# A change to a kernel

A Trainium2 kernel in raw Bass. Each change is traced through the code before it is run; then its result is given, and at the end why.

## The inputs

The reference program's inputs, by name, type and shape:

~~~text
x: float32 [8, 256, 256]
cond_1024: float32 [8, 256]
ctx_1024: float32 [8, 77, 256]
mask_BxS2_bf1: bool [8, 77]
mask_SxS_bk0: bool [256, 256]
L0_xcond_adaLN_W: float32 [256, 2304]
L0_xcond_adaLN_b: float32 [2304]
L0_xcond_norm1_w: float32 [256]
L0_xcond_qkv_W: float32 [256, 768]
L0_xcond_attn_out_W: float32 [256, 256]
L0_xcond_normc_w: float32 [256]
L0_xcond_cq_W: float32 [256, 256]
L0_xcond_ck_W: float32 [256, 256]
L0_xcond_cv_W: float32 [256, 256]
L0_xcond_co_W: float32 [256, 256]
L0_xcond_norm2_w: float32 [256]
L0_xcond_mlp_W1: float32 [256, 1024]
L0_xcond_mlp_b1: float32 [1024]
L0_xcond_mlp_W2: float32 [1024, 256]
L0_xcond_mlp_b2: float32 [256]
L1_xcond_w_ada: float32 [256, 2304]
L1_xcond_b_ada: float32 [2304]
L1_xcond_w_qkv: float32 [256, 768]
L1_xcond_b_qkv: float32 [768]
L1_xcond_w_so: float32 [256, 256]
L1_xcond_b_so: float32 [256]
L1_xcond_w_q: float32 [256, 256]
L1_xcond_b_q: float32 [256]
L1_xcond_w_kv: float32 [256, 512]
L1_xcond_b_kv: float32 [512]
L1_xcond_w_co: float32 [256, 256]
L1_xcond_b_co: float32 [256]
L1_xcond_w_m1: float32 [256, 2048]
L1_xcond_b_m1: float32 [2048]
L1_xcond_w_m2: float32 [1024, 256]
L1_xcond_b_m2: float32 [256]
L2_xcond_W_mod: float32 [256, 1536]
L2_xcond_b_mod: float32 [1536]
L2_xcond_W_qkv: float32 [256, 768]
L2_xcond_b_qkv: float32 [768]
L2_xcond_W_proj: float32 [256, 256]
L2_xcond_b_proj: float32 [256]
L2_xcond_W_qc: float32 [256, 256]
L2_xcond_b_qc: float32 [256]
L2_xcond_W_kvc: float32 [256, 512]
L2_xcond_b_kvc: float32 [512]
L2_xcond_W_cproj: float32 [256, 256]
L2_xcond_b_cproj: float32 [256]
L2_xcond_W_mlp1: float32 [256, 1024]
L2_xcond_b_mlp1: float32 [1024]
L2_xcond_W_mlp2: float32 [1024, 256]
L2_xcond_b_mlp2: float32 [256]
L3_xcond_ln_gamma: float32 [256]
L3_xcond_ln_beta: float32 [256]
L3_xcond_Wq: float32 [256, 256]
L3_xcond_Wk: float32 [256, 256]
L3_xcond_Wv: float32 [256, 256]
L3_xcond_router_W: float32 [768, 3]
L3_xcond_router_b: float32 [3]
L3_xcond_e_w1: float32 [3, 768, 512]
L3_xcond_e_b1: float32 [3, 512]
L3_xcond_e_w2: float32 [3, 512, 256]
L3_xcond_e_b2: float32 [3, 256]
L3_xcond_gate_w1: float32 [768, 256]
L3_xcond_gate_b1: float32 [256]
L3_xcond_gate_w2: float32 [256, 256]
L3_xcond_gate_b2: float32 [256]
L3_xcond_out_w: float32 [256, 256]
L3_xcond_out_b: float32 [256]
~~~

## The kernel

This version passes the check below. Parts that the changes do not touch are left out, as marked.

~~~python
from contextlib import ExitStack
import concourse.bass as bass
from concourse import mybir
ALU = mybir.AluOpType
ACT = mybir.ActivationFunctionType
F32 = mybir.dt.float32
U8 = mybir.dt.uint8
I32 = mybir.dt.int32
AX_X = mybir.AxisListType.X
P = 128
B, S, D = 8, 256, 256
SC = 77
SCP = 96
H, HD = 16, 16
CT = D // P
QT = S // P
HPT = P // HD
PAIR = 2
TURNS = B // PAIR
HID = 4 * D
HT_N = HID // P
E_N, RH = 3, 512
M3 = E_N * RH // P + CT
NEG = -3.4028234663852886e38
TAKEN = -3.0e38
# ... lines 26 to 30 left out
SELF = {0: (2, 2), 1: (4, 1), 2: (2, 2)}
CROSS = (4, 1)
def groups(hg):
    return QT * H // hg
class Mark:
    def __init__(self, sem, per):
        self.sem, self.per, self.credit = sem, per, max(per)
    def base(self, l):
        return self.credit + TURNS * sum(self.per[:l])
    def of(self, l, i, k):
        return i * self.per[l] + (self.base(l) + k)
    def before(self, l, i, k):
        return i * self.per[l] + (self.base(l) - self.per[l] + k)
# ... lines 44 to 46 left out
def ends(l):
    a, c = NSELF[l] // 2, NCROSS // 2
    return [a, 2 * a, 2 * a + c, 2 * a + 2 * c]
def between(l):
    e = ends(l)
    at = {}
# ... lines 53 to 58 left out
def tail(l):
# ... lines 60 to 63 left out
    else:
        first[4:4] = [("T2", 1)]
    first[1:1] = [("OC", 1)]
    return first + [("MO", 0)] + [(x, 1) for x in m] + [("MO", 1)]
def projection_uses(l):
# ... lines 69 to 75 stand in the diff
    else:
        uses = both(("T0", "A"), ("VC", "A"))
        uses += both(("Q", "A")) + both(("S", "A")) + both(("PT", "A"))
        uses += both(("EV", "A")) + both(("RL", "A")) + both(("RT", "V"))
# ... lines 80 to 83 left out
NSELF = [PAIR * groups(SELF[l][0]) for l in range(3)]
NCROSS = PAIR * groups(CROSS[0])
NG = [n + NCROSS for n in NSELF] + [0]
USES = [projection_uses(l) for l in range(4)]
INDEX = [{(n, j): k for k, (n, j, _) in enumerate(u)} for u in USES]
# ... lines 89 to 94 stand in the diff
           ("L3_xcond_ln_gamma", 2), ("L3_xcond_ln_beta", 2), ("L3_xcond_e_b1", 12), ("L3_xcond_gate_b1", 2)]
ROW, NROW = {}, 0
for _n, _k in VECTORS:
# ... lines 98 to 100 left out
ROWS_IN = [sum(NPRE[:l + 1]) for l in range(3)]
PRE_MODS = 1 + ROWS_IN[2] + 3
PRE_RAW = PRE_MODS + 3
PRE_ALL = PRE_RAW + 3
# ... lines 105 to 111 stand in the diff
def padded(VP, j, t, n):
    return VP[0:n, j, t].rearrange("p h e (u d) -> p h (e u) d", d=HD)[:, :, 0:4:3, :]
def V3(VP, j):
    return VP[0:SCP, j, 0].rearrange("p h e w -> p (h e w)")[:, 0:D]
LINKS = {}
PRE_DVE_VAR = 2 * B + 1
PRE_DVE_CTX = PRE_DVE_VAR + 4 + B
def build(nc, a, out):
    A = lambda l, n: a[f"L{l}_xcond_{n}"]
    with ExitStack() as ctx:
        def sb(name, shape, dt=F32):
# ... lines 123 to 125 left out
        X = sb("X", [P, B, QT, D])
# ... lines 127 to 134 left out
        qT = sb("qT", [P, PAIR, CT, S])
        kT = sb("kT", [P, PAIR, CT, S])
# ... lines 137 to 139 left out
        ctxT = sb("ctxT", [P, CT, B * SC])
        ctxnT = sb("ctxnT", [P, CT, B * SC])
        kcT = sb("kcT", [P, CT, B * SC])
        cs = sb("cs", [P, PAIR, CT, SCP])
        mods = sb("mods", [P, 3, 12, B])
        cols = sb("cols", [P, PAIR, 12])
        vec = sb("vec", [P, NROW])
        bq = sb("bq", [P, 2, 4])
        ident = sb("ident", [P, P])
# ... lines 149 to 151 left out
        maskC = sb("maskC", [P, B, SC])
        maskCj = sb("maskCj", [P, PAIR, SC])
# ... lines 154 to 165 left out
        left2 = maskC[:, :, :].rearrange("p (n h) k -> p n h k", n=2)
        rden = sb("rden", [P, CT * S])
        sums = sb("sums", [P, PAIR, QT, H])
# ... lines 169 to 171 left out
        ve = sb("ve", [P, PAIR, QT])
        rstd = sb("rstd", [P, PAIR, QT])
        mhalf = sb("mhalf", [P, 8])
        anchor = gates[:, 0, 1, 0:M3 * B].rearrange("p (m b) -> p m b", b=B)
        anc = sb("anc", [P, PAIR, M3])
        ranchor = sb("ranchor", [E_N, B + 1])
        ranc = sb("ranc", [E_N, PAIR])
# ... lines 179 to 182 left out
        stage = probs[:, :, :].rearrange("p a b -> p (a b)")
        scratch = nc.dram_tensor("gate_rows", [3, B, 3 * D], F32, kind="Internal").ap()
        bank = [ctx.enter_context(nc.psum_tensor(f"bank{n}", [P, 512], F32)) for n in range(8)]
        pj, ps, pt, po, pn = bank[0:2], bank[2:4], bank[4:6], bank[6], bank[7]
# ... lines 187 to 193 left out
        s_pre_full = sem("prelude_bank_full")
        s_pre_empty = sem("prelude_bank_emptied_by_scalar")
# ... lines 196 to 204 left out
        def mark(name, per):
            m = Mark(sem(name), tuple(per))
            credited.append(m)
            return m
        full = mark("projection_bank_full", [len(u) for u in USES])
        emptied = {"A": mark("bank_emptied_by_scalar", COUNT["A"]), "V": mark("bank_emptied_by_vector", COUNT["V"])}
# ... lines 211 to 223 stand in the diff
        added = mark("residual_added", [6, 6, 6, 2])
        picked = mark("batch_columns_copied", [2, 2, 2, 2])
        gates_in = [mark(f"gates_landed{j}", [16, 16, 16, 0]) for j in range(PAIR)]
        keys_in = [mark(f"masked_keys_landed{j}", [256, 256, 256, 0]) for j in range(PAIR)]
# ... lines 228 to 241 left out
        def lay(buf, items):
            got, at = {}, 0
# ... lines 244 to 271 left out
        VC = lambda l, name: ROW[f"L{l}_xcond_{name}"]
# ... lines 273 to 279 left out
        def wait_taken(eng, l, i, name, j):
            k = INDEX[l][name, j]
            m = emptied[USES[l][k][2]]
            eng.wait_ge(m.sem, m.of(l, i, ORDER[l][k]))
        def wait_free(eng, l, i, name, j, *needs):
# ... lines 285 to 292 left out
            for owner, k_ in least.items():
                eng.wait_ge(emptied[owner].sem, emptied[owner].of(l, i, k_))
            return pj[k % 2]
        def bank_of(l, name, j):
            return pj[INDEX[l][name, j] % 2]
        def wait_group(eng, m, l, i, n, start=0):
            if n >= start:
                eng.wait_ge(m.sem, m.of(l, i, n - start + 1))
# ... lines 301 to 311 stand in the diff
            cross = n >= NSELF[l]
            hg, kts = CROSS if cross else SELF[l]
            g, per = n - NSELF[l] * cross, H // hg
            return cross, g // (QT * per), g // per % QT, g % per * hg, hg, kts, SCP if cross else kts * P, SCP if cross else P
        def layer_done(eng, l):
            eng.drain().then_inc(s_phase, 1)
            eng.wait_ge(s_phase, 5 * (l + 1))
# ... lines 319 to 325 left out
        def _(sp):
# ... lines 327 to 357 left out
            for l in range(4):
# ... lines 359 to 384 left out
                if l == 3:
                    with sp.Fori(0, TURNS) as i:
                        for j in range(PAIR):
                            sp.wait_ge(added.sem, added.of(3, i, j + 1))
                            sp.dma_start(out[bass.ds(i * PAIR + j, 1)].rearrange("o (t p) d -> p (o t) d", p=P),
                                         X[:, bass.ds(i * PAIR + j, 1)].rearrange("p o t d -> p (o t) d")).then_inc(s_out, 16)
                    sp.wait_ge(s_out, 16 * B)
                else:
                    sp.wait_ge(s_pre_empty, KEYS_IN[l])
                    with sp.Fori(0, TURNS) as i:
                        for j in range(PAIR):
                            sp.wait_ge(added.sem, added.before(l, i, 5 + j))
                            sp.dma_start(gates[:, j].rearrange("p g d -> p (g d)"),
# ... lines 398 to 404 stand in the diff
                                sp.dma_start(KM[HD * h:HD * (h + 1), j, :, h, :], kT[HD * h:HD * (h + 1), j, :, :]).then_inc(keys_in[j].sem, 16)
                        for j in range(PAIR):
                            wait_group(sp, scored, l, i, (j + 1) * NSELF[l] // 2 - 1)
                            for h in range(HPT):
                                sp.dma_start(KM[HD * h:HD * (h + 1), j, :, h, 0:SC],
                                             kcT[HD * h:HD * (h + 1), :, bass.ds((i * PAIR + j) * SC, SC)]).then_inc(keys_in[j].sem, 16)
# ... lines 411 to 413 left out
        def _(pool):
# ... lines 415 to 422 left out
            nc.gpsimd.memset(mhalf[:, :], -0.5).then_inc(s_pre_pool, 1)
# ... lines 424 to 426 left out
            nc.gpsimd.tensor_tensor(rden[0:SC, 16:24], rden[0:SC, 8:16], mhalf[0:SC, :], ALU.pow).then_inc(s_pre_pool, 1)
            pool.wait_ge(s_pre_full, PRE_MODS)
            pool.wait_ge(s_gates_out, 16 * 9)
            for j in range(PAIR):
# ... lines 431 to 461 stand in the diff
        def _(pe):
            uses = [0]
# ... lines 464 to 471 left out
            def mm(dst, pairs):
                for n, (x, y) in enumerate(pairs):
                    last = nc.tensor.matmul(dst, x, y, start=(n == 0), stop=(n == len(pairs) - 1))
                return last
# ... lines 476 to 492 left out
            for l in range(3):
# ... lines 494 to 496 left out
                at = 0
# ... lines 498 to 505 left out
            for norm in range(2):
# ... lines 507 to 509 left out
                for b0 in range(0, B, 3):
                    b_ = pre_bank()
                    for b in range(b0, min(b0 + 3, B)):
                        for c in range(CT):
                            at = (c * 3 + b - b0) * SC
# ... lines 515 to 518 left out
            def context_keys(l):
                src = ctxnT if l == 2 else ctxT
# ... lines 521 to 532 left out
            def channels_out(l, i, name, j, w, at, rhs, *needs, ks=CT):
                b_ = wait_free(pe, l, i, name, j, *needs)
# ... lines 535 to 544 stand in the diff
                x = lambda k: hT[:, j, k, :]
                o = lambda k: oT[:, j, k, :]
                if name == "VC":
                    pe.wait_ge(picked.sem, picked.of(l, i, j + 1))
                    b_ = wait_free(pe, l, i, "VC", j)
                    mm(b_[0:SCP, 0:D], [(cs[:, j, k, :], w["cv"][:, k, :]) for k in range(CT)]).then_inc(full.sem, 1)
                elif name in ("O", "OC"):
                    cross = name == "OC"
                    pe.wait_ge(normed.sem, normed.of(l, i, 2 * cross + j + 1))
# ... lines 554 to 556 left out
                elif name == "QC":
                    channels_out(l, i, "QC", j, w["cq"], 0, x, "T1")
# ... lines 559 to 565 stand in the diff
                    for half in range(2):
                        at = half * HID + m * P
                        last = mm(b_[:, half * S:(half + 1) * S], [(w["m1"][:, k, at:at + P], x(k)) for k in range(CT)])
# ... lines 569 to 571 left out
            def attentions(l, i):
                e = ends(l)
                for step in range(NG[l] + SUM_LAG):
                    if step < NG[l]:
                        n = step
# ... lines 577 to 583 stand in the diff
                        wait_group(pe, exped, l, i, n - 2)
                        for x in range(hg):
                            h = h0 + x
# ... lines 587 to 590 left out
                    if 0 <= step - 2 < NG[l]:
                        n = step - 2
                        cross, j, qt, h0, hg, kts, width, kp_ = parts(l, n)
                        if l == 1 and cross:
                            pe.wait_ge(chosen.sem, chosen.of(l, i, n - NSELF[l] + 1))
# ... lines 596 to 598 left out
                        for x in range(hg):
                            for k in range(kts):
                                at = (x * kts + k) * P
# ... lines 602 to 607 stand in the diff
                        if n in (0, *e):
                            k = 2 * cross + j
                            if k:
                                pe.wait_ge(normed.sem, normed.of(l, i, k))
# ... lines 612 to 622 stand in the diff
                            quad, c = h % HPT // 2, h // HPT
                            at = slice(c * S + qt * P, c * S + (qt + 1) * P)
# ... lines 625 to 631 left out
                    for name, j in between(l).get(step, ()):
                        use(l, i, name, j)
            for l in range(3):
                w = W[l]
                pe.wait_ge(s_w[l], LOADED[l])
                context_keys(l)
                with pe.Fori(0, TURNS) as i:
                    for j in range(PAIR):
# ... lines 640 to 647 stand in the diff
                        use(l, i, name, j)
                layer_done(pe, l + 1)
# ... lines 650 to 653 left out
            for m in range(M3):
                for k in range(CT):
                    lhs = W3["e1a"][:, m // 4, k, m % 4 * P:(m % 4 + 1) * P] if m < 4 * E_N else W3["g1a"][:, k, (m - 4 * E_N) * P:(m - 4 * E_N + 1) * P]
                    last = nc.tensor.matmul(b_[:, m * B:(m + 1) * B], lhs, cT[:, k, :], start=(k == 0), stop=(k == CT - 1))
            mm(b_[0:E_N, M3 * B:(M3 + 1) * B], [(W3["ra"][:, k, :], cT[:, k, :]) for k in range(CT)]).then_inc(s_pre_full, 1)
            with pe.Fori(0, TURNS) as i:
                for j in range(PAIR):
                    to_channels(l, i, j, 0)
                    pe.wait_ge(picked.sem, picked.of(l, i, j + 1))
                    b_ = wait_free(pe, l, i, "VC", j)
                    mm(b_[0:SCP, 0:D], [(cs[:, j, k, :], w["cv"][:, k, :]) for k in range(CT)]).then_inc(full.sem, 1)
                for j in range(PAIR):
                    channels_out(l, i, "Q", j, w["wq"], 0, lambda k: hT[:, j, k, :], "T0")
                for j in range(PAIR):
                    b_ = wait_free(pe, l, i, "S", j, "Q")
# ... lines 669 to 692 left out
                for j in range(PAIR):
                    for m in range(M3 // 2):
                        ws, at = (w["e1"][:, m // 2], m % 2 * 2 * P) if m < 2 * E_N else (w["g1"], 0)
# ... lines 696 to 712 left out
        def _(act):
# ... lines 714 to 784 left out
                last.then_inc(emptied["A"].sem, 1)
            def queries(l, i, j, cross):
                name = "QC" if cross else "Q"
                wait_full(act, l, i, name, j)
                b_ = bank_of(l, name, j)
                scale = SCALE3 if l == 3 else SCALE
                if l in (1, 2):
                    for c in range(CT):
                        bias = bq[:, l - 1, 2 * cross + c:2 * cross + c + 1]
                        last = ident_(qT[:, j, c, :], b_[:, c * S:(c + 1) * S], bias=bias, scale=scale)
                else:
                    last = nc.scalar.activation(qT[:, j].rearrange("p c s -> p (c s)"), b_[:, :], ACT.Copy, scale=scale)
                last.then_inc(emptied["A"].sem, 1)
            def use(l, i, name, j):
# ... lines 799 to 804 left out
                elif name[0] == "M" and name != "MO":
                    hid, m = hidden(j, l), int(name[1:])
                    wait_full(act, l, i, name, j)
                    b_ = bank_of(l, name, j)
                    if l == 1:
                        nc.scalar.activation(hid[:, m, :], b_[:, 0:S], ACT.Silu, bias=vec[:, B1[l] + m:B1[l] + m + 1]).then_inc(silu_done.sem, 1)
                    else:
                        for x in range(2):
                            k = 2 * m + x
# ... lines 814 to 821 stand in the diff
                        wait_group(act, summed, l, i, n - 4)
                        copy_(probsT[0:kp_, n % 4, :], pt[n % 2][0:kp_, :]).then_inc(copied[0].sem, 1)
                    if step < NG[l]:
                        n = step
                        cross, j, qt, h0, hg, kts, width, kp_ = parts(l, n)
                        wait_group(act, maxed, l, i, n)
                        wait_group(act, turned, l, i, n - 4)
                        keys_ = SC if cross else width
                        for x in range(hg):
                            acc = {} if l == 1 and cross else {"accum_out": sums[:, j, qt, h0 + x:h0 + x + 1]}
# ... lines 832 to 837 stand in the diff
                wait_full(act, l, i, "VC", j)
                b_ = bank_of(l, "VC", j)
# ... lines 840 to 843 left out
                last.then_inc(emptied["A"].sem, 1)
            for l in range(3):
                context_keys(l)
                with act.Fori(0, TURNS) as i:
                    for j in range(PAIR):
# ... lines 849 to 858 stand in the diff
                layer_done(act, l + 1)
            l = 3
# ... lines 861 to 863 left out
            nc.scalar.activation(ranchor[:, 0:B], b_[0:E_N, M3 * B:(M3 + 1) * B], ACT.Identity, bias=rb[:, 0:1]).then_inc(s_pre_empty, 1)
            with act.Fori(0, TURNS) as i:
# ... lines 866 to 876 left out
                    last.then_inc(emptied["A"].sem, 1)
# ... lines 878 to 892 left out
                for j in range(PAIR):
                    hid = hidden(j, l)
# ... lines 895 to 900 left out
                        last.then_inc(emptied["A"].sem, 1)
# ... lines 902 to 907 left out
                    copy_(hT[:, j].rearrange("p c s -> p (c s)"), bank_of(l, "RR", j)[:, :]).then_inc(emptied["A"].sem, 1)
        @block.vector
        def _(dve):
# ... lines 911 to 913 left out
            def link(ins):
                links[0] += 1
                ins.then_inc(dve_own.sem, 1)
            def settle():
                l, i = where
                dve.wait_ge(dve_own.sem, dve_own.of(l, i, links[0]))
# ... lines 920 to 954 left out
            def statistics(l, i, j, n):
                b = i * PAIR + j
                hold(dve)
                for t in range(QT):
                    link(nc.vector.bn_stats(stats[:, j, t, :], X[:, bass.ds(b, 1), t, :].rearrange("p o d -> p (o d)")))
                settle()
                hold(dve)
                for t in range(QT):
                    link(nc.vector.bn_aggr(mv[:, j, t, :], stats[:, j, t, :]))
                settle()
                nc.vector.tensor_scalar(ve[:, j, :], mv[:, j, :, 1], EPS[l], None, ALU.add).then_inc(var_ready.sem, 1)
            def normalise(l, i, j, n):
                b = i * PAIR + j
                dve.wait_ge(rstd_ready.sem, rstd_ready.of(l, i, 2 * n + j + 1))
                for t in range(QT):
                    last = nc.vector.tensor_scalar(xh[:, j, t, :], X[:, bass.ds(b, 1), t, :].rearrange("p o d -> p (o d)"),
                                                   mv[:, j, t, 0:1], rstd[:, j, t:t + 1], ALU.subtract, ALU.mult)
                last.then_inc(xh_ready.sem, 1)
            def residual(l, i, j, n, name):
# ... lines 974 to 983 left out
                if row is not None:
                    bb = brow[:, row, :].unsqueeze(1).to_broadcast([P, QT, D])
                    nc.vector.tensor_tensor(u, b_, bb, ALU.add).then_inc(emptied["V"].sem, 1)
                    wait_taken(dve, l, i, name, j)
                    if gate:
                        link(nc.vector.tensor_tensor(u, u, g, ALU.mult))
                        settle()
                else:
                    nc.vector.tensor_tensor(u, b_, g, ALU.mult).then_inc(emptied["V"].sem, 1)
# ... lines 993 to 1019 stand in the diff
                for c in range(CT):
                    last = nc.vector.tensor_scalar(kT[:, j, c, :], b_[:, c * S:(c + 1) * S], vec[:, BK[l] + c:BK[l] + c + 1], None, ALU.add)
                last.then_inc(emptied["V"].sem, 1)
            def values(l, i, j):
                wait_full(dve, l, i, "V0", j)
                b_ = bank_of(l, "V0", j)
                for t in range(QT):
                    last = nc.vector.tensor_copy(padded(VP, j, t, P), b_[:, t * D:(t + 1) * D].rearrange("p (h e d) -> p h e d", e=2, d=HD))
                last.then_inc(emptied["V"].sem, 1)
# ... lines 1029 to 1035 stand in the diff
                nc.vector.tensor_copy(o, rsum[:, :, :].unsqueeze(3).to_broadcast([P, QT, H, HD])).then_inc(spread.sem, 1)
            def heads_out(l, i, j, cross):
# ... lines 1038 to 1045 stand in the diff
                    rv = rden[:, :].rearrange("p (c s) -> p c s", c=CT)
                    link(nc.vector.tensor_tensor(ov[:, :, SHIFT:S], pv[:, :, 0:S - SHIFT], rv[:, :, 0:S - SHIFT], ALU.mult))
                    last = nc.vector.tensor_tensor(ov[:, :, 0:SHIFT], pv[:, :, S - SHIFT:S], rv[:, :, S - SHIFT:S], ALU.mult)
# ... lines 1049 to 1058 left out
            def maxima(l, i, n):
                cross, j, qt, h0, hg, kts, width, kp_ = parts(l, n)
# ... lines 1061 to 1088 left out
                else:
                    nc.vector.tensor_reduce(nmax[:, n % 4, 0:hg], sc, AX_X, ALU.max, negate=True).then_inc(maxed.sem, 1)
            def strike(l, i, n):
                cross, j, qt, h0, hg, kts, width, kp_ = parts(l, n)
# ... lines 1093 to 1101 stand in the diff
                    if step - SUM_LAG in e:
                        k = e.index(step - SUM_LAG)
                        heads_out(l, i, k % 2, k // 2)
                    if step < NG[l]:
# ... lines 1106 to 1112 stand in the diff
                        wait_group(dve, summed, l, i, n - 4)
                        nc.vector.tensor_copy(probsT[0:kp_, n % 4, :], pt[n % 2][0:kp_, :]).then_inc(copied[1].sem, 1)
                    if step in e:
                        k = e.index(step)
                        spread_sums(l, i, k % 2, k // 2)
                    for k in range(3):
                        n = k // 2
                        if step == e[k] + OUT_AT + RES_LAG:
                            residual(l, i, k % 2, n, "OC" if n else "O")
# ... lines 1122 to 1141 stand in the diff
                    for name, j in tail(l):
                        if name == "OC":
                            residual(l, i, 1, 1, "OC")
                            statistics(l, i, 1, 2)
                            normalise(l, i, 1, 2)
                        elif name == "MO":
# ... lines 1148 to 1173 stand in the diff
                    nc.vector.tensor_reduce(nmax[:, j, 0:QT], sc, AX_X, ALU.max, negate=True).then_inc(dve3.sem, 1)
                for j in range(PAIR):
                    wait_taken(dve, l, i, "S", j)
# ... lines 1177 to 1187 left out
                    nc.vector.tensor_tensor(rp[:, j, :, :], b_, nmax[:, 2 + j, 0:QT].unsqueeze(2).to_broadcast([P, QT, E_N]), ALU.subtract).then_inc(emptied["V"].sem, 1)
# ... lines 1189 to 1202 left out
                for j in range(PAIR):
                    for e in range(E_N):
# ... lines 1205 to 1208 left out
                        last.then_inc(emptied["V"].sem, 1)
                        wait_taken(dve, l, i, f"E{e}", j)
                for j in range(PAIR):
                    wait_full(dve, l, i, "GO", j)
# ... lines 1213 to 1218 stand in the diff
                    u = probs[:, j, :].rearrange("p (t d) -> p t d", t=QT)
                    dve.wait_ge(act3.sem, act3.of(l, i, 3 + j))
                    link(nc.vector.tensor_scalar(g, g, 1.0, 0.5, ALU.add, ALU.mult))
                    wait_full(dve, l, i, "OUT", j)
                    b_ = bank_of(l, "OUT", j)[:, :].rearrange("p (t d) -> p t d", t=QT)
                    nc.vector.tensor_tensor(u, b_, brow[:, 4, :].unsqueeze(1).to_broadcast([P, QT, D]), ALU.add).then_inc(emptied["V"].sem, 1)
                    settle()
                    wait_taken(dve, l, i, "OUT", j)
                    link(nc.vector.tensor_tensor(u, u, g, ALU.mult))
# ... lines 1228 to 1234 stand in the diff
    import concourse.bacc as bacc
    from concourse.bass_utils import run_bass_kernel_spmd as run
    nc = bacc.Bacc("TRN2", target_bir_lowering=False, num_devices=1)
# ... lines 1238 to 1252 left out
~~~

## The check

Each version is built for the chip and then run in the instruction-level simulator with its race detector on. The run must end, and the outputs must be finite and agree with the reference within bounds. A version can fail by a data race, a semaphore race, a deadlock, NaN or inf, wrong values, a read of memory that it has not written, or a refusal by the build. The simulator fills memory that was never written with NaN and refuses most reads of bytes that still belong to an earlier tile. The race detector takes semaphore waits and drains, with what follows from them, as order. Queue order serves between TensorE's matmuls and transposes, except in the row-tile case below; on another engine it does not order a compute instruction's write after an earlier compute instruction's read, whatever the distance. It also counts as data races, when nothing orders them, two engines on one PSUM bank and 32-partition quadrant, reads included; two matmuls from different row tiles of one tiling mode into one bank and quadrant; and two Pool instructions in which different Q7 cores both read or both write the same 16 partitions, the cores being counted from each operand's start partition. A wait on an engine's compute instruction covers its earlier compute instructions. Most reads of SBUF or PSUM bytes last written under another tensor's name are refused, padding included.

## Change 1, to the kernel above

~~~diff
--- before.py
+++ after.py
@@ -69,7 +69,7 @@
     both = lambda *names: [(n, j, o) for j in range(PAIR) for n, o in names]
     if l < 3:
         uses = both(("T0", "A"))
-        uses += both(("Q", "A"), ("K", "A" if l == 0 else "V"), ("V0", "V"))
+        uses += both(("K", "A" if l == 0 else "V"), ("Q", "A"), ("V0", "V"))
         owner = {"VC": "A", "O": "V", "T1": "A", "QC": "A", "OC": "V", "T2": "A", "MO": "V"}
         rest = [x for step in sorted(between(l)) for x in between(l)[step]] + tail(l)
         uses += [(n, j, owner.get(n, "V" if l == 1 else "A")) for n, j in rest]
@@ -89,6 +89,8 @@
 ORDER = [[sum(x[2] == u[k][2] for x in u[:k + 1]) for k in range(len(u))] for u in USES]
 COUNT = {o: [sum(x[2] == o for x in u) for u in USES] for o in "AV"}
 NLN = (3, 3, 3, 1)
+def by_vector(l, n):
+    return n % 2 == 1 and not (l == 1 and n >= NSELF[l])
 VECTORS = [("L0_xcond_norm1_w", 2), ("L0_xcond_normc_w", 2), ("L0_xcond_norm2_w", 2), ("L0_xcond_mlp_b1", 8),
            ("L1_xcond_b_qkv", 6), ("L1_xcond_b_q", 2), ("L1_xcond_b_kv", 4), ("L1_xcond_b_m1", 16),
            ("L2_xcond_b_qkv", 6), ("L2_xcond_b_qc", 2), ("L2_xcond_b_kvc", 4), ("L2_xcond_b_mlp1", 8),
@@ -105,7 +107,8 @@
 KEY_BANKS = CT * ((B * SC + 511) // 512)
 KEYS_IN = [PRE_ALL - ROWS_IN[2] + (l + 1) * KEY_BANKS for l in range(4)]
 PRE_LOADS = 2 + len(VECTORS) + 3 + 6
-DVE_LINKS = (174, 316, 40, 32)
+FIRST = 8
+DVE_LINKS = (170, 296, 36, 32)
 def mod_rows(KM, l):
     n = (0, 9 * D, 18 * D, 24 * D)
     return KM[0:B].rearrange("p j c h s -> p (j c h s)")[:, n[l]:n[l + 1]]
@@ -211,13 +214,15 @@
         var_ready = mark("variance_ready", [2 * n for n in NLN])
         rstd_ready = mark("rstd_ready", [2 * n for n in NLN])
         xh_ready = mark("tokens_normalised", [2 * n for n in NLN])
-        rope_ready = mark("rope_done", [2, 0, 0, 0])
+        rope_ready = mark("rope_done", [4, 0, 0, 0])
         scored = mark("scores_ready", NG)
         maxed = mark("max_ready", NG)
         exped = mark("exp_ready", NG)
         chosen = mark("topk_applied", [0, NCROSS, 0, 0])
         turned = mark("probs_transposed", NG)
-        copied = [mark(f"probsT_copied_{n}", [g // 2 for g in NG]) for n in ("scalar", "vector")]
+        copied = [mark(f"probsT_copied_{n}", [sum(by_vector(l, g) == (n == "vector") for g in range(NG[l])) for l in range(4)]) for n in ("scalar", "vector")]
+        sums_turned = mark("denominators_transposed", [4, 4, 4, 0])
+        sums_copied = mark("denominators_copied", [4, 4, 4, 0])
         spread = mark("denominators_spread", [4, 4, 4, 0])
         summed = mark("values_summed", NG)
         normed = mark("heads_normalised", [4, 4, 4, 0])
@@ -301,11 +306,10 @@
             else:
                 eng.wait_ge(m.sem, m.before(l, i, m.per[l] + n - start + 1))
         def wait_copied(eng, l, i, n):
-            m = copied[n % 2]
-            if n >= 0:
-                eng.wait_ge(m.sem, m.of(l, i, n // 2 + 1))
-            else:
-                eng.wait_ge(m.sem, m.before(l, i, m.per[l] + (n // 2) + 1))
+            g = n % NG[l]
+            m = copied[by_vector(l, g)]
+            k = sum(by_vector(l, x) == by_vector(l, g) for x in range(g + 1))
+            eng.wait_ge(m.sem, m.of(l, i, k) if n >= 0 else m.before(l, i, k))
         def hold(eng):
             eng.sem_inc(s_held[eng is vector_engine[0]], 1)
         def parts(l, n):
@@ -398,7 +402,7 @@
                                          scratch[l, bass.ds(i * PAIR + j, 1), :].to_broadcast([P, 3 * D])).then_inc(gates_in[j].sem, 16)
                         for j in range(PAIR):
                             if l == 0:
-                                sp.wait_ge(rope_ready.sem, rope_ready.of(l, i, j + 1))
+                                sp.wait_ge(rope_ready.sem, rope_ready.of(l, i, 2 * j + 1))
                             else:
                                 wait_taken(sp, l, i, "K", j)
                             for h in range(HPT):
@@ -431,31 +435,42 @@
                 nc.gpsimd.memset(KM[:, j].rearrange("p c h s -> p (c h s)"), 0.0).then_inc(s_const, 1)
             pool.drain().then_inc(s_phase, 1)
             pool.wait_ge(s_phase, 5)
+            def inverse(l, i, k):
+                pool.wait_ge(var_ready.sem, var_ready.of(l, i, k + 1))
+                nc.gpsimd.tensor_tensor(rstd[:, k % 2, :], ve[:, k % 2, :], mhalf[:, 0:QT], ALU.pow).then_inc(rstd_ready.sem, 1)
+            def pick(l, i, j):
+                b = i * PAIR + j
+                if l < 3:
+                    last = emptied["A"]
+                    k = INDEX[l]["T2", j]
+                    pool.wait_ge(last.sem, last.before(l, i, ORDER[l][k]))
+                    if l == 0:
+                        nc.gpsimd.tensor_copy(maskCj[:, j, :], maskC[:, bass.ds(b, 1), :].rearrange("p o k -> p (o k)"))
+                    nc.gpsimd.tensor_copy(cols[:, j, :], mods[:, l, :, bass.ds(b, 1)].rearrange("p c o -> p (c o)"))
+                else:
+                    pool.wait_ge(added.sem, added.before(l, i, j + 1))
+                    nc.gpsimd.tensor_copy(anc[:, j, :], anchor[:, :, bass.ds(b, 1)].rearrange("p c o -> p (c o)"))
+                    nc.gpsimd.tensor_copy(ranc[:, j:j + 1], ranchor[:, bass.ds(b, 1)])
+                    nc.gpsimd.tensor_copy(kT[:, j, :, 0:SC], kcT[:, :, bass.ds(b * SC, SC)])
+                src = ctxnT if l == 2 else ctxT
+                nc.gpsimd.tensor_copy(cs[:, j, :, 0:SC], src[:, :, bass.ds(b * SC, SC)]).then_inc(picked.sem, 1)
+            def turn(l, i, more):
+                for j in range(PAIR):
+                    pick(l, i, j)
+                for k in range(2, 2 * NLN[l]):
+                    inverse(l, i, k)
+                if more:
+                    for k in range(PAIR):
+                        inverse(l, i + 1, k)
             for l in range(4):
+                for k in range(PAIR):
+                    inverse(l, 0, k)
                 pool.wait_ge(s_pre_empty, KEYS_IN[l] + (l == 3))
                 if l == 3:
                     pool.wait_ge(s_mask, 1)
-                with pool.Fori(0, TURNS) as i:
-                    src = ctxnT if l == 2 else ctxT
-                    for j in range(PAIR):
-                        b = i * PAIR + j
-                        if l < 3:
-                            last = emptied["A"]
-                            k = INDEX[l]["T2", j]
-                            pool.wait_ge(last.sem, last.before(l, i, ORDER[l][k]))
-                            if l == 0:
-                                nc.gpsimd.tensor_copy(maskCj[:, j, :], maskC[:, bass.ds(b, 1), :].rearrange("p o k -> p (o k)"))
-                            nc.gpsimd.tensor_copy(cols[:, j, :], mods[:, l, :, bass.ds(b, 1)].rearrange("p c o -> p (c o)"))
-                        else:
-                            pool.wait_ge(added.sem, added.before(l, i, j + 1))
-                            nc.gpsimd.tensor_copy(anc[:, j, :], anchor[:, :, bass.ds(b, 1)].rearrange("p c o -> p (c o)"))
-                            nc.gpsimd.tensor_copy(ranc[:, j:j + 1], ranchor[:, bass.ds(b, 1)])
-                            nc.gpsimd.tensor_copy(kT[:, j, :, 0:SC], kcT[:, :, bass.ds(b * SC, SC)])
-                        nc.gpsimd.tensor_copy(cs[:, j, :, 0:SC], src[:, :, bass.ds(b * SC, SC)]).then_inc(picked.sem, 1)
-                    for n in range(NLN[l]):
-                        for j in range(PAIR):
-                            pool.wait_ge(var_ready.sem, var_ready.of(l, i, 2 * n + j + 1))
-                            nc.gpsimd.tensor_tensor(rstd[:, j, :], ve[:, j, :], mhalf[:, 0:QT], ALU.pow).then_inc(rstd_ready.sem, 1)
+                with pool.Fori(0, TURNS - 1) as i:
+                    turn(l, i, True)
+                turn(l, TURNS - 1, False)
                 if l < 3:
                     layer_done(pool, l + 1)
         @block.tensor
@@ -535,10 +550,13 @@
                 for c in range(2):
                     last = mm(b_[:, c * S:(c + 1) * S], [(w[:, k, at + c * P:at + (c + 1) * P], rhs(k)) for k in range(ks)])
                 last.then_inc(full.sem, 1)
-            def tokens_out(l, i, name, j, w, at, lhs, *needs, ks=CT):
+            def tokens_out(l, i, name, j, w, at, lhs, *needs, ks=CT, late=None):
                 b_ = wait_free(pe, l, i, name, j, *needs)
                 for t in range(QT):
-                    last = mm(b_[:, t * D:(t + 1) * D], [(lhs(k)[:, t * P:(t + 1) * P], w[:, k, at:at + D]) for k in range(ks)])
+                    for k in range(ks):
+                        if late and t == 0 and k == ks - 2:
+                            wait_taken(pe, l, i, late, j)
+                        last = nc.tensor.matmul(b_[:, t * D:(t + 1) * D], lhs(k)[:, t * P:(t + 1) * P], w[:, k, at:at + D], start=(k == 0), stop=(k == ks - 1))
                 last.then_inc(full.sem, 1)
             def use(l, i, name, j):
                 w = W[l]
@@ -559,7 +577,7 @@
                 elif name == "MO":
                     hid = hidden(j, l)
                     last = HT_N - 1 if l == 1 else HT_N // 2 - 1
-                    tokens_out(l, i, "MO", j, w["m2"], 0, lambda k: hid[:, k, :], f"M{last}", ks=HT_N)
+                    tokens_out(l, i, "MO", j, w["m2"], 0, lambda k: hid[:, k, :], f"M{last - (2 if l == 1 else 1)}", ks=HT_N, late=f"M{last}")
                 elif l == 1:
                     m = int(name[1:])
                     b_ = wait_free(pe, l, i, name, j, "T2")
@@ -577,7 +595,7 @@
                         cross, j, qt, h0, hg, kts, width, kp_ = parts(l, n)
                         if n in (0, *e):
                             if l == 0 and not cross:
-                                pe.wait_ge(rope_ready.sem, rope_ready.of(l, i, j + 1))
+                                pe.wait_ge(rope_ready.sem, rope_ready.of(l, i, 2 * j + 2))
                             else:
                                 wait_taken(pe, l, i, "QC" if cross else "Q", j)
                             pe.wait_ge(keys_in[j].sem, keys_in[j].of(l, i, 256 if cross else 128))
@@ -602,6 +620,13 @@
                                 keys_ = SC if cross else P
                                 last = nc.tensor.transpose(pt[n % 2][0:keys_, at:at + P], probs[:, n % 4, x * width + k * P:x * width + k * P + keys_], ident[:, :])
                         last.then_inc(turned.sem, 1)
+                    if step - 2 in e:
+                        k = e.index(step - 2)
+                        pe.wait_ge(spread.sem, spread.of(l, i, k + 1))
+                        for t in range(QT):
+                            for c in range(CT):
+                                last = nc.tensor.transpose(pn[:, c * S + t * P:c * S + (t + 1) * P], rden[:, t * D + c * P:t * D + (c + 1) * P], ident[:, :])
+                        last.then_inc(sums_turned.sem, 1)
                     if 0 <= step - SUM_LAG < NG[l]:
                         n = step - SUM_LAG
                         cross, j, qt, h0, hg, kts, width, kp_ = parts(l, n)
@@ -612,11 +637,6 @@
                             else:
                                 pe.wait_ge(normed.sem, normed.before(l, i, 4))
                             wait_taken(pe, l, i, "VC" if cross else "V0", j)
-                        if n + 1 in e:
-                            pe.wait_ge(spread.sem, spread.of(l, i, 2 * cross + j + 1))
-                            for t in range(QT):
-                                for c in range(CT):
-                                    nc.tensor.transpose(pn[:, c * S + t * P:c * S + (t + 1) * P], rden[:, t * D + c * P:t * D + (c + 1) * P], ident[:, :])
                         wait_copied(pe, l, i, n)
                         for x in range(0, hg, 2):
                             h = h0 + x
@@ -640,8 +660,8 @@
                         to_channels(l, i, j, 0)
                     for j in range(PAIR):
                         x = lambda k: hT[:, j, k, :]
-                        channels_out(l, i, "Q", j, w["qkv"], 0, x, "T0")
-                        channels_out(l, i, "K", j, w["qkv"], D, x)
+                        channels_out(l, i, "K", j, w["qkv"], D, x, "T0")
+                        channels_out(l, i, "Q", j, w["qkv"], 0, x)
                         tokens_out(l, i, "V0", j, w["qkv"], 2 * D, x)
                     attentions(l, i)
                     for name, j in tail(l):
@@ -814,8 +834,9 @@
                             last = nc.scalar.activation(hid[:, k, :], b_[:, x * S:(x + 1) * S], ACT.Gelu_apprx_tanh, bias=vec[:, B1[l] + k:B1[l] + k + 1])
                         last.then_inc(emptied["A"].sem, 1)
             def attentions(l, i):
+                e = ends(l)
                 for step in range(NG[l] + SUM_LAG):
-                    if 0 <= step - 2 < NG[l] and step % 2 == 0:
+                    if 0 <= step - 2 < NG[l] and not by_vector(l, step - 2):
                         n = step - 2
                         kp_ = parts(l, n)[-1]
                         wait_group(act, turned, l, i, n)
@@ -832,6 +853,10 @@
                             last = nc.scalar.activation(probs[:, n % 4, x * width:x * width + keys_], ps[n % 2][:, x * width:x * width + keys_],
                                                         ACT.Exp, bias=nmax[:, n % 4, x:x + 1], **acc)
                         last.then_inc(exped.sem, 1)
+                    if step - 2 in e:
+                        k = e.index(step - 2) + 1
+                        act.wait_ge(sums_turned.sem, sums_turned.of(l, i, k))
+                        copy_(rden[:, :], pn[:, :]).then_inc(sums_copied.sem, 1)
                     for name, j in between(l).get(step, ()):
                         use(l, i, name, j)
             def values(l, i, j):
@@ -849,10 +874,10 @@
                         act.wait_ge(picked.sem, picked.of(l, i, j + 1))
                         channels(l, i, j, 0)
                     for j in range(PAIR):
-                        queries(l, i, j, 0)
                         if l == 0:
                             wait_full(act, l, i, "K", j)
                             copy_(kT[:, j].rearrange("p c s -> p (c s)"), bank_of(l, "K", j)[:, :]).then_inc(emptied["A"].sem, 1)
+                        queries(l, i, j, 0)
                     attentions(l, i)
                     for name, j in tail(l):
                         use(l, i, name, j)
@@ -993,27 +1018,21 @@
                     wait_taken(dve, l, i, name, j)
                 nc.vector.tensor_tensor(x, x, u, ALU.add).then_inc(added.sem, 1)
                 dve.wait_ge(added.sem, added.of(l, i, 2 * n + j + 1))
-            def rope(l, i, j):
-                wait_taken(dve, l, i, "Q", j)
-                wait_taken(dve, l, i, "K", j)
+            def rope(l, i, j, name):
+                wait_taken(dve, l, i, name, j)
                 hold(dve)
-                swap = stage[:, j * 1024:(j + 1) * 1024]
-                n = swap.shape[1] // P // 2
+                x = name == "Q"
+                r = (qT if x else kT)[:, j].rearrange("p c s -> p (c s)")
+                swap = stage[:, (2 * j + x) * 512:(2 * j + x + 1) * 512]
+                n = 512 // P
                 c, s = (m[:, :].unsqueeze(1).to_broadcast([P, n, P]) for m in (cosT, sinT))
-                for x, raw in enumerate((qT, kT)):
-                    r = raw[:, j].rearrange("p c s -> p (c s)")
-                    link(nc.vector.stream_shuffle(swap[:, x * 512:(x + 1) * 512], r, [p ^ (HD // 2) for p in range(32)]))
+                link(nc.vector.stream_shuffle(swap, r, [p ^ (HD // 2) for p in range(32)]))
                 settle()
-                for x, raw in enumerate((qT, kT)):
-                    r = raw[:, j].rearrange("p c s -> p (c s)").rearrange("p (n w) -> p n w", w=P)
-                    w = swap[:, x * 512:(x + 1) * 512].rearrange("p (n w) -> p n w", w=P)
-                    link(nc.vector.tensor_tensor(r, r, c, ALU.mult))
-                    link(nc.vector.tensor_tensor(w, w, s, ALU.mult))
+                rv, wv = (m.rearrange("p (n w) -> p n w", w=P) for m in (r, swap))
+                link(nc.vector.tensor_tensor(rv, rv, c, ALU.mult))
+                link(nc.vector.tensor_tensor(wv, wv, s, ALU.mult))
                 settle()
-                for x, raw in enumerate((qT, kT)):
-                    r = raw[:, j].rearrange("p c s -> p (c s)")
-                    last = nc.vector.tensor_tensor(r, r, swap[:, x * 512:(x + 1) * 512], ALU.add)
-                last.then_inc(rope_ready.sem, 1)
+                nc.vector.tensor_tensor(r, r, swap, ALU.add).then_inc(rope_ready.sem, 1)
             def keys(l, i, j):
                 wait_full(dve, l, i, "K", j)
                 b_ = bank_of(l, "K", j)
@@ -1029,7 +1048,7 @@
             def spread_sums(l, i, j, cross):
                 wait_group(dve, exped, l, i, ends(l)[2 * cross + j] - 1)
                 if l == 1 and cross:
-                    settle()
+                    dve.wait_ge(chosen.sem, chosen.of(l, i, ends(l)[2 + j] - NSELF[l]))
                 link(nc.vector.reciprocal(rsum[:, :, :], sums[:, j, :, :]))
                 settle()
                 o = rden[:, :].rearrange("p (t h d) -> p t h d", t=QT, h=H)
@@ -1038,8 +1057,7 @@
                 wait_group(dve, summed, l, i, ends(l)[2 * cross + j] - 1)
                 o = oT[:, j].rearrange("p c s -> p (c s)")
                 bias = BV.get((l, cross))
-                link(nc.vector.tensor_copy(rden[:, :], pn[:, :]))
-                settle()
+                dve.wait_ge(sums_copied.sem, sums_copied.of(l, i, 2 * cross + j + 1))
                 if l == 1 and not cross:
                     ov = o.rearrange("p (c s) -> p c s", c=CT)
                     pv = po[:, :].rearrange("p (c s) -> p c s", c=CT)
@@ -1093,9 +1111,10 @@
                 wait_group(dve, exped, l, i, n)
                 settle()
                 p = probs[:, n % 4, 0:hg * width].rearrange("p (h k) -> p h k", h=hg)[:, :, 0:SC]
-                nc.vector.scalar_tensor_tensor(p, left2[:, n % 2], TAKEN, p, ALU.is_equal, ALU.mult).then_inc(chosen.sem, 1)
-                dve.wait_ge(chosen.sem, chosen.of(l, i, n - NSELF[l] + 1))
-                link(nc.vector.tensor_reduce(sums[:, j, qt, h0:h0 + hg], p, AX_X, ALU.add))
+                for x in range(hg):
+                    last = nc.vector.scalar_tensor_tensor(p[:, x, :], left2[:, n % 2, x, :], TAKEN, p[:, x, :], ALU.is_equal, ALU.mult,
+                                                          accum_out=sums[:, j, qt, h0 + x:h0 + x + 1])
+                last.then_inc(chosen.sem, 1)
             def attentions(l, i):
                 e = ends(l)
                 for step in range(NG[l] + SUM_LAG + 1):
@@ -1106,7 +1125,7 @@
                         maxima(l, i, step)
                     if l == 1 and NSELF[l] <= step - 1 < NG[l]:
                         strike(l, i, step - 1)
-                    if 0 <= step - 2 < NG[l] and step % 2 == 1:
+                    if 0 <= step - 2 < NG[l] and by_vector(l, step - 2):
                         n = step - 2
                         kp_ = parts(l, n)[-1]
                         wait_group(dve, turned, l, i, n)
@@ -1122,20 +1141,16 @@
                             statistics(l, i, k % 2, n + 1)
                         if step == e[k] + OUT_AT + NORM_LAG:
                             normalise(l, i, k % 2, n + 1)
-            for l in range(3):
-                with dve.Fori(0, TURNS) as i:
-                    links[0] = 0
+            def turn(l, i, more):
+                    links[0] = FIRST
                     where[:] = [l, i]
-                    for j in range(PAIR):
-                        statistics(l, i, j, 0)
-                    for j in range(PAIR):
-                        normalise(l, i, j, 0)
                     for j in range(PAIR):
                         if l > 0:
                             keys(l, i, j)
+                        else:
+                            rope(l, i, j, "K")
+                            rope(l, i, j, "Q")
                         values(l, i, j)
-                        if l == 0:
-                            rope(l, i, j)
                     if l > 0:
                         dve.wait_ge(s_brow, sum(BROW_N[:l + 1]))
                     attentions(l, i)
@@ -1148,26 +1163,41 @@
                             if l == 0 and j == 0:
                                 dve.wait_ge(s_brow, BROW_N[0])
                             residual(l, i, j, 2, "MO")
+                            if j == 0 and more:
+                                for x in range(PAIR):
+                                    statistics(l, i + 1, x, 0)
+                                wait_taken(dve, l, i, "T2", PAIR - 1)
+                                for x in range(PAIR):
+                                    normalise(l, i + 1, x, 0)
                         elif l == 1 and name[0] == "M":
                             hid, m = hidden(j, l), int(name[1:])
                             dve.wait_ge(silu_done.sem, silu_done.of(l, i, j * HT_N + m + 1))
                             b_ = bank_of(l, name, j)
                             c = B1[l] + HT_N + m
                             nc.vector.scalar_tensor_tensor(hid[:, m, :], b_[:, S:2 * S], vec[:, c:c + 1], hid[:, m, :], ALU.add, ALU.mult).then_inc(emptied["V"].sem, 1)
-                    LINKS[l] = links[0]
+            def first_norm(l):
+                links[0] = 0
+                where[:] = [l, 0]
+                for j in range(PAIR):
+                    statistics(l, 0, j, 0)
+                for j in range(PAIR):
+                    normalise(l, 0, j, 0)
+                assert links[0] == FIRST, links[0]
+            for l in range(3):
+                first_norm(l)
+                with dve.Fori(0, TURNS - 1) as i:
+                    turn(l, i, True)
+                    LINKS[l] = links[0] - FIRST
+                turn(l, TURNS - 1, False)
                 layer_done(dve, l + 1)
             l = 3
             dve.wait_ge(s_brow, sum(BROW_N))
             dve.wait_ge(s_pre_empty, KEYS_IN[3] + 1)
             bh = vec[:, VC(3, "e_b1"):VC(3, "e_b1") + M3].unsqueeze(2).to_broadcast([P, M3, B])
             nc.vector.tensor_tensor(anchor[:, :, :], anchor[:, :, :], bh, ALU.add).then_inc(s_mask, 1)
-            with dve.Fori(0, TURNS) as i:
-                links[0] = 0
+            def last_layer(l, i, more):
+                links[0] = FIRST
                 where[:] = [l, i]
-                for j in range(PAIR):
-                    statistics(l, i, j, 0)
-                for j in range(PAIR):
-                    normalise(l, i, j, 0)
                 for j in range(PAIR):
                     wait_full(dve, l, i, "S", j)
                     sc = bank_of(l, "S", j)[:, 0:QT * SC].rearrange("p (t k) -> p t k", t=QT)
@@ -1213,6 +1243,12 @@
                     g = kT[:, j].rearrange("p c s -> p (c s)").rearrange("p (t d) -> p t d", t=QT)
                     b_ = bank_of(l, "GO", j)[:, :].rearrange("p (t d) -> p t d", t=QT)
                     nc.vector.tensor_tensor(g, b_, brow[:, 3, :].unsqueeze(1).to_broadcast([P, QT, D]), ALU.add).then_inc(emptied["V"].sem, 1)
+                if more:
+                    for j in range(PAIR):
+                        statistics(l, i + 1, j, 0)
+                    for j in range(PAIR):
+                        wait_taken(dve, l, i, "RR", j)
+                        normalise(l, i + 1, j, 0)
                 for j in range(PAIR):
                     b = i * PAIR + j
                     g = kT[:, j].rearrange("p c s -> p (c s)").rearrange("p (t d) -> p t d", t=QT)
@@ -1228,7 +1264,11 @@
                     settle()
                     x = X[:, bass.ds(b, 1)].rearrange("p o t d -> p (o t) d")
                     nc.vector.tensor_tensor(x, x, u, ALU.add).then_inc(added.sem, 1)
-                LINKS[3] = links[0]
+            first_norm(3)
+            with dve.Fori(0, TURNS - 1) as i:
+                last_layer(3, i, True)
+                LINKS[3] = links[0] - FIRST
+            last_layer(3, TURNS - 1, False)
         assert tuple(LINKS[l] for l in range(4)) == DVE_LINKS, LINKS
 def kernel(**inputs):
     import numpy as np
~~~

### Trace

1. Hunks in diff order.
 - USES puts K before Q.
 - by_vector splits the probsT copies between ACT and DVE.
 - DVE_LINKS becomes (170, 296, 36, 32), with FIRST = 8.
 - rope_ready counts 4; `copied` is recounted; sums_turned and sums_copied are new.
 - wait_copied is rewritten; SP waits for 2j+1 of rope.
 - Pool gets inverse/pick/turn, with the last turn peeled.
 - PE: MO gets a `late` wait, the rope wait becomes 2j+2, and the rden transposes into pn (bank 7) move to step e+2.
 - ACT: copies by by_vector, copies pn to rden, takes K before Q.
 - DVE: rope is split per tensor, heads_out loses its pn copy, and strike uses accum_out into sums.
 - DVE: the next turn's first norm moves into the current turn, in all four layers.

2. USES order. For l=0 the use indices are T0 0,1; K0 2, Q0 3, V0_0 4, K1 5, Q1 6, V0_1 7. PE issues K, Q, V0 per j, ACT takes K then `queries` per j, and DVE takes V0 per j. For l>0 DVE takes K0, V0_0, K1, V0_1. Every owner's order equals the ORDER count. Q has no "T0" need of its own, but K, issued just before on PE, carries it. Q1 on bank 0 needs V0_0 taken; DVE reaches that after rope K0 and Q0, which need only ACT. No cycle.

3. Copy counts. NG is 48, 32, 48. For l=1 the cross groups 16..31 all go to ACT, so scalar is [24, 24, 24, 0] and vector [24, 8, 24, 0]. ACT and DVE use the same predicate. wait_copied at l=1, n=19: g=19, scalar, k = 8 + 4 = 12, the twelfth scalar copy. At n=-1, l=1: g=31, k=24, `before` gives the end of the previous turn. At l=2, i=0 the layer barrier stands in front. The counts hold.

4. rope. Increments run K0, Q0, K1, Q1 = 1, 2, 3, 4. SP waits 1 and 3, PE 2 and 4, as needed. `swap` takes columns (2j+x)*512, up to 2048, one probs slot each. Could the shuffle overwrite probs still read by PE's last transposes? It follows `wait_taken(dve, l, i, name, j)`; ACT took that bank after PE's later matmul, so the earlier transposes are covered. ACT's first exp waits on maxed, which DVE posts after both ropes. Closed.

5. Denominators. In l=0, e = [16, 32, 40, 48]. DVE writes rden at step 16 and posts spread; PE at step 18 waits spread and transposes into pn; ACT at step 18 waits sums_turned and writes rden; DVE heads_out waits sums_copied.
 Could PE's next write of pn meet ACT's earlier read? PE waits spread k+1, which DVE issues after heads_out k, which waited sums_copied k, provided SUM_LAG is at most 8. Could the next spread overwrite rden under heads_out's reads? `link(reciprocal)` then `settle()` stands between, and that wait covers the earlier DVE reads.
 The last group needs PE step 50 inside range(48 + SUM_LAG), so SUM_LAG of at least 3; that constant is left out. ACT step e+2 needs maxed e+2 from DVE's earlier step, and the PE transposes precede `use`, so no cycle appears. ACT and VectorE may read PSUM, and pn is a separate bank.

6. Links. l=0: old rope 6 per j, new 3 per call over 4 calls, so 12 either way; heads_out loses 4: 174-4=170. l=1 loses 4 plus 16 strikes: 296. l=2: 36. Turn i starts at 8; with `more` it adds the next 8, so LINKS = total - 8. of(l, i, per+8) equals of(l, i+1, 8). The last turn adds none and ends at per. Consistent.

7. Early norm. After MO j=0, DVE runs statistics for i+1, then waits T2 of j=1, then normalises. var_ready, rstd_ready and xh_ready still rise in order, since OC 1's norm 2 is in the tail before MO 0.
 Does bn_aggr overwrite mv under the previous normalise? The settle after bn_stats covers it. Does Pool overwrite rstd under its reader? Pool waits var_ready, posted after that settle. Is xh still read by PE? T2 taken for j=1 follows PE's transposes. X of the next pair is not touched by this turn's residuals. Layer 3 waits RR per j in the same role; the lines that use xh there, and residual's choice of `u`, are left out.

8. Pool. Turn i is picks, inverses 2..5, then i+1's 0 and 1; DVE asks in the same order. The first inverses move ahead of the s_pre_empty wait; they read ve and mhalf, the latter behind the drain and s_phase. The pow operands are SBUF, legal on GpSimd. Layer 3 has range(2, 2), then the next two; first_norm(3) comes after s_mask is posted. No hang.

9. MO late. l=0, l=2: last=3, M2 covers hid 0..5, and k=ks-2=6 waits M3. l=1: M5 covers hid 0..5, and k=6 waits M7, which covers hid 6 and 7. The matmul group itself is unchanged.

10. strike. Each head's scalar_tensor_tensor writes p and one sums column; all shapes are [P, 77]. The removed wait on chosen had also closed the read of left2[n%2] against maxima(n+2)'s write. What orders it now? maxima(n+2) waits scored(n+2), and PE posts that before its own wait for chosen(n), so that gives nothing. maxima's middle is left out.
 The link total helps: 296 less 24 for statistics and 4 for reciprocals is 268, which fits 16 per cross group. Four heads times two rounds of a max and a replace make 16, in which a first max read is settled before left2 is written. That would close it, by inference only. spread_sums waits chosen 8 and 16, the ends of each j, so sums are complete there.

11. Weighing. No printed line shows a cycle, a miscount or an unordered access. The riskiest new accesses are left2's reuse, inferred closed by a settle inside maxima, and the early xh write, closed by `wait_taken(dve, l, i, "T2", PAIR - 1)`. The forecast is a pass, with a data race the likeliest alternative.

Verdict before the run: it passes the check (chance of passing: 75 in 100).

### Result

The version failed with a data race.

~~~text
PsumBankConflict: PSUM bank conflict (core 0): Activation READ(bank1) and the earlier PE WRITE(bank1) both use PSUM bank 1, partitions 0-31, and nothing orders them: the earlier instruction is PE instruction #111 and engine Activation is only synchronized with PE instructions through #101.
Prior Instruction I-1333 :  PE Matmult out=[dt.float32@bank1_set+384:[[512, 128], [1, 128]]] in=[dt.float32@ident_set:[[128, 128], [1, 128]], dt.float32@xh_set+896:[[1024, 128], [1, 128]]] start_tensor_calc=True stop_tensor_calc=True is_transpose=True tile_size=(128, 128) tile_position=(0, 0)  update:S[projection_bank_full]++1
Current Instruction I-5361 : ACT Activation wait:S[prelude_bank_full]>=26 out=[dt.float32@kcT_set+616:[[1232, 128], [1, 512]]] in=[dt.float32@bank1_set:[[512, 128], [1, 512]], 0, 1, 0] func=ActivationFunctionType.Copy  update:S[prelude_bank_emptied_by_scalar]++1
~~~

## Trying a fix

The message sets a PE transpose of `xh` into bank 1 against Activation's copy of bank 1 to `kcT`, which waits for `prelude_bank_full` 26. PE is #111; Activation is ordered only through #101. Offset 896 is 512 + 256 + 128: T0 of j=1. The copy belongs to `context_keys`. The credited `emptied` marks do not count prelude reads, so turn 0 passes `wait_free`. Before the change, Pool waited for `s_pre_empty` at `KEYS_IN[l]`, then posted `rstd_ready`; DVE wrote `xh`, PE turned it. The change puts `inverse(l, 0, k)` ahead of that wait, cutting the chain in every layer. The repair must put Activation's prelude reads before T0. Moving Pool's wait back in front restores this and needs no new count; later inverses already follow it.

~~~diff
--- before.py
+++ after.py
@@ -464,7 +464,7 @@
                         inverse(l, i + 1, k)
             for l in range(4):
+                pool.wait_ge(s_pre_empty, KEYS_IN[l] + (l == 3))
                 for k in range(PAIR):
                     inverse(l, 0, k)
-                pool.wait_ge(s_pre_empty, KEYS_IN[l] + (l == 3))
                 if l == 3:
                     pool.wait_ge(s_mask, 1)
~~~

Both first inverses now follow Activation's last prelude read of the layer, so `rstd_ready`, `xh_ready` and T0 follow it too. No count changes. Activation's `context_keys` needs nothing from the first norm, and in layer 3 DVE posts `s_mask` before `first_norm(3)`, so no cycle appears. The remaining risk is a fault that this one hid: the reuse of `left2`, or the early `xh` against left-out lines of `residual`. A pass is likelier. Chance of passing: 80 in 100.

The patched version failed with a data race.

~~~text
RaceCondition: Single-core race (core 0)
WRITE(kT) without proper synchronization with prior op READ(kT) which is DVE instruction #472, but this WRITE is only synchronized with DVE instructions through #470.
Prior Instruction I-8251 : DVE TensorTensor wait:S[vector_own_step]>=R[DVE_tmp_8248] out=[dt.float32@X_set:R[DVE_tmp_7886][[4096, 128], [1, 512]]] in=[dt.float32@X_set:R[DVE_tmp_7886][[4096, 128], [1, 512]], dt.float32@kT_set+512:[[1024, 128], [1, 512]]] op=AluOpType.add  update:S[residual_added]++1
Current Instruction I-5400 : ACT Activation wait:S[projection_bank_full]>=R[Activation_tmp_5397] out=[dt.float32@kT_set+512:[[1024, 128], [1, 512]]] in=[dt.float32@bank1_set:[[512, 128], [1, 512]], 0, 1, 0] func=ActivationFunctionType.Copy  update:S[bank_emptied_by_scalar]++1
~~~

### A second try, on top of the first

The run shows the bank fault gone and a second one that it hid. DVE's #472, an add into `X` that posts `residual_added`, reads `kT` at offset 512, j=1; Activation's copy, ordered through #470, overwrites it. That is layer 0's K copy: `kT` is likely `u` in `residual`. Formerly the next turn's `normalise` followed every residual, so T0 and K followed too. The change runs it after MO of j=0, so only `residual(l, i, 0, 2, "MO")` stays ahead. `wait_full` for K then carries nothing of the j=1 add. The copy must wait for `added` of the previous turn, 5 + j, as SP does for `gates`. That keeps the early norm. In layers 1 and 2 DVE writes `kT` after its own wait; in layer 3 Pool waits for `added`.

~~~diff
--- before.py
+++ after.py
@@ -877,4 +877,5 @@
                         if l == 0:
                             wait_full(act, l, i, "K", j)
+                            act.wait_ge(added.sem, added.before(l, i, 5 + j))
                             copy_(kT[:, j].rearrange("p c s -> p (c s)"), bank_of(l, "K", j)[:, :]).then_inc(emptied["A"].sem, 1)
                         queries(l, i, j, 0)
~~~

The copy of K now follows the previous turn's final add for the same j, which is DVE's last read of that half. In turn 0 the credit of 6 meets counts 5 and 6. DVE posts these adds before its ropes wait for K, so no cycle appears, and no count changes. Another buffer of the old chain, such as one that layer 3 reuses in left-out lines, could still race; a pass is likelier. Chance of passing: 77 in 100.

The patched version passed the check.

The runs confirm both lost orders; the patched version was not run on a chip. The patch cures them, but gives up the early start of the first inverses in layers 0 to 2. A PE wait for `s_pre_empty` before the first T0 of a layer should keep it. "cutting the chain in every layer" is false: layer 3 keeps DVE's `s_pre_empty` wait. "only `residual(l, i, 0, 2, "MO")` stays ahead" omits the O and OC residuals. The `added` wait is redundant for j=0.

## Why change 1 failed

Two engines' accesses to one PSUM bank and 32-partition quadrant need an order, reads included, by the check's bank rule. Before the change Pool's wait gave it through the first norm; in layers 0 to 2 no printed line replaced it. A buffer likewise needs its last read ordered before the next overwrite. A chip could meet the bank fault: the Trainium skill's page "PSUM — Partial Sum Buffer" says the hardware does not arbitrate such collisions and colliding readers mostly get wrong data. PE may also overwrite the keys before ACT reads them.

The trace in hindsight. Step 8 went wrong. It noted that "The first inverses move ahead of the s_pre_empty wait", then tested only the operands `ve` and `mhalf` and whether a hang followed. It assumed that the wait protected only Pool's own reads. The printed diff showed the wait in front of the removed block, and so of every `rstd_ready` increment of the layer, and `normalise` waits on that before posting `xh_ready`. `pj` is `bank[0:2]`, and PE runs `context_keys(l)` just before `to_channels(l, i, j, 0)` with no printed wait on `s_pre_empty` between them.

Step 11's "No printed line shows a cycle, a miscount or an unordered access" does not hold: the diff prints how both orders are lost, though the read in Activation's `context_keys` and `residual`'s choice of `u` stand in left-out lines and are known from the messages. Step 2 looked for cycles in the bank order but never asked who last held bank 1 before the first turn.

Step 7 missed the second lost order, which the second run reported once the first fault was gone. It noted that `residual`'s choice of `u` is left out, and it checked `xh`, `mv`, `rstd` and `X` under the early norm, but not what the old place of that norm had ordered for other engines through T0 and K, here the reuse of `kT` by ACT in layer 0.

The `left2` suspicion of step 10 stands on lines that the patched version leaves unchanged, and that version passed. Step 10's inference was not contradicted. The counts of steps 3 and 6 hold when recounted.

To carry over. When a change moves one engine's work ahead of a wait or of its own earlier work, follow the semaphores that work posts and list every later access on other engines that the old place ordered through them, here the first turn's reuse of banks filled in the prelude and the next turn's overwrite of `kT`.
